# A change to a kernel

A Trainium2 kernel in raw Bass. Each change is traced through the code before it is run; then its result is given, and at the end why.

## The inputs

From the reference program:

~~~python
kernel_name = 'mk_seq_postln_d2_jaxref_r8_107ed4'
~~~

The reference program's inputs, by name, type and shape:

~~~text
L0_attn_x: float32 [16, 256, 128]
L0_attn_W_qkv: float32 [128, 384]
L0_attn_b_qkv: float32 [384]
L0_attn_W_proj: float32 [128, 128]
L0_attn_b_proj: float32 [128]
L0_ffn_q_nw: float32 [255, 128]
L0_ffn_q_nb: float32 [255]
L0_ffn_q_w1: float32 [256, 128, 16]
L0_ffn_q_b1: float32 [256, 16]
L0_ffn_q_w2: float32 [256, 16, 128]
L0_ffn_q_b2: float32 [256, 128]
L0_ffn_k_nw: float32 [255, 128]
L0_ffn_k_nb: float32 [255]
L0_ffn_k_w1: float32 [256, 128, 16]
L0_ffn_k_b1: float32 [256, 16]
L0_ffn_k_w2: float32 [256, 16, 128]
L0_ffn_k_b2: float32 [256, 128]
L0_ffn_v_nw: float32 [255, 128]
L0_ffn_v_nb: float32 [255]
L0_ffn_v_w1: float32 [256, 128, 16]
L0_ffn_v_b1: float32 [256, 16]
L0_ffn_v_w2: float32 [256, 16, 128]
L0_ffn_v_b2: float32 [256, 128]
L0_ffn_f_nw: float32 [255, 128]
L0_ffn_f_nb: float32 [255]
L0_ffn_f_w1: float32 [256, 128, 16]
L0_ffn_f_b1: float32 [256, 16]
L0_ffn_f_w2: float32 [256, 16, 128]
L0_ffn_f_b2: float32 [256, 128]
L1_attn_Wg: float32 [128, 128]
L1_attn_bg: float32 [128]
L1_attn_Wv: float32 [128, 128]
L1_attn_bv: float32 [128]
L1_attn_Wd: float32 [128, 128]
L1_attn_bd: float32 [128]
L1_ffn_Wqkv: float32 [6, 128, 3072]
L1_ffn_q_scale: float32 [6, 64]
L1_ffn_k_scale: float32 [6, 64]
L1_ffn_Wo: float32 [6, 1024, 128]
L1_ffn_ln_g: float32 [6, 128]
L1_ffn_ln_b: float32 [6, 128]
L1_ffn_W1: float32 [6, 128, 682]
L1_ffn_b1: float32 [6, 682]
L1_ffn_W2: float32 [6, 341, 128]
L1_ffn_b2: float32 [6, 128]
~~~

## The kernel

This version passes the check below. Parts that the changes do not touch are left out, as marked.

~~~python
from contextlib import ExitStack
import numpy as np
import concourse.bass as bass
from concourse import mybir
F32 = mybir.dt.float32
BF16 = mybir.dt.bfloat16
F32R = mybir.dt.float32r
U32 = mybir.dt.uint32
I32 = mybir.dt.int32
ALU = mybir.AluOpType
ACT = mybir.ActivationFunctionType
AX_X = mybir.AxisListType.X
SEQS = 16
T = 256
D = 128
# ... lines 16 to 21 left out
        def _(pool):
            for semaphore in semaphores[0::4]:
                pool.sem_clear(semaphore)
        @block.vector
        def _(dve):
            for semaphore in semaphores[1::4]:
                dve.sem_clear(semaphore)
        @block.scalar
        def _(act):
            for semaphore in semaphores[2::4]:
                act.sem_clear(semaphore)
        @block.sync
        def _(sp):
            for semaphore in semaphores[3::4]:
                sp.sem_clear(semaphore)
A_HEADS = 16
A_DH = D // A_HEADS
A_G = 4
A_GP = 8
# ... lines 41 to 46 left out
def causal_attention(nc, dram, X, rows_dram, ident):
    with ExitStack() as ctx:
        def sb(name, shape, dt=F32):
            return ctx.enter_context(nc.sbuf_tensor("a_" + name, shape, dt))
# ... lines 51 to 71 left out
        V = sb("V", [128, 2, 2, A_HEADS, 32])
        mx = sb("mx", [128, 2, A_HEADS])
# ... lines 74 to 78 left out
        rden = sb("rden", [128, 2, 2, 8])
# ... lines 80 to 88 left out
        banks = [ctx.enter_context(nc.psum_tensor(f"a_bank{i}", [128, 512], F32)) for i in range(8)]
# ... lines 90 to 94 left out
        def wait(eng, name, seq, per=1, part=None):
# ... lines 96 to 98 left out
        block = ctx.enter_context(nc.Block())
# ... lines 100 to 307 left out
        def _(act):
            act.wait_ge(s["bias_done"], 1)
            act.wait_ge(s["memset_done"], 5)
            def first_piece(k, job):
# ... lines 312 to 315 left out
                for g in range(2):
                    G = 2 * (job % 4) + g
# ... lines 318 to 320 left out
            def exponentials(p, was, job):
                if not live(p):
                    return
                i, j = SCORE_JOBS[job]
                wait(act, "st_done", p, jobs, job + 1)
                if job == 0:
                    wait(act, "pv_done", p - 2, 4)
                dst = PTb[:, was, i, :, :] if j == 0 else PTa[:, was, i, 2 * (j - 1):2 * j, :]
                nc.scalar.activation(dst.rearrange("p g t -> p (g t)"), banks[job % 4][:], ACT.Exp,
                                     scale=float(A_DH) ** -0.5).then_inc(s["pt_ready"], 1)
# ... lines 331 to 342 left out
            def residual(t):
                if not live(t):
                    return
                wait(act, "out_done", t)
                wait(act, "mean_done", t - 1)
                nc.scalar.activation(r[:], banks[7][:, 0:T], ACT.Identity, bias=p_bias[:, 0:1]).then_inc(s["r_ready"], 1)
# ... lines 349 to 420 left out
        def _(dve):
# ... lines 422 to 426 left out
            def rest_of(k, job):
# ... lines 428 to 434 left out
                for g in range(2):
                    G = 2 * (job % 4) + g
# ... lines 437 to 541 left out
def layouts_a(i):
# ... lines 543 to 547 left out
    bias = np.zeros((2, A_GP, 2, 8, A_DH), np.float32)
    bias[..., :n, :] = b[0:2]
    bias = bias.reshape(2, A_GP, 2, 64)
# ... lines 551 to 557 left out
def constants_a():
    late = np.triu(np.ones((128, 128), bool), 1)
# ... lines 560 to 565 left out
        for block, piece in enumerate(pieces):
# ... lines 567 to 571 left out
DEPTH = 8
LEAVES = 2 ** DEPTH
LW = 16
NG = 8
GT = SEQS * T // NG
CHUNKS = 32
CHUNK_LEAVES = LEAVES // CHUNKS
SLOTS = 64
SG = 4
SGROUPS = SLOTS // SG
NT = SEQS * T // 128
PIECES = 3
BROWS = CHUNK_LEAVES * (PIECES + 1)
# ... lines 585 to 591 stand in the diff
PIECES_EARLY = 20
BATCH = 2
NB = SEQS // BATCH
BT = BATCH * T
BTILES = BT // 128
def standardise(nc, dram, X, XN, ident):
    with ExitStack() as ctx:
        def sb(name, shape, dt=F32):
            return ctx.enter_context(nc.sbuf_tensor("n_" + name, shape, dt))
# ... lines 601 to 614 left out
        block = ctx.enter_context(nc.Block())
# ... lines 616 to 647 left out
        def _(act):
            act.wait_ge(s["memset_done"], 3)
            for b in range(NB):
                act.wait_ge(s["var_done"], b + 1)
                nc.scalar.activation(sd[:, b % 2, :], ps_var[:, b % 2, 0:BTILES], ACT.Sqrt).then_inc(s["sd_ready"], 1)
                act.wait_ge(s["sd_ready"], b + 1)
                if b >= 2:
                    act.wait_ge(s["inv_ready"], b - 1)
                nc.scalar.activation(root[:, b % 2, :], sd[:, b % 2, :], ACT.Sqrt, bias=eps[:, 0:1]).then_inc(s["root_ready"], 1)
        @block.gpsimd
        def _(pool):
            nc.gpsimd.memset(eps[:], 1e-5).then_inc(s["memset_done"], 1)
            nc.gpsimd.memset(mean_w[:], 1.0 / D).then_inc(s["memset_done"], 1)
            nc.gpsimd.memset(var_w[:], 1.0 / (D - 1)).then_inc(s["memset_done"], 1)
            for b in range(NB):
                pool.wait_ge(s["xc_ready"], b + 1)
                if b >= 3:
                    pool.wait_ge(s["var_done"], b - 2)
                nc.gpsimd.tensor_tensor(xsq[:, b % 3, :], xc[:, b % 4, :], xc[:, b % 4, :], ALU.mult).then_inc(s["xsq_ready"], 1)
        @block.vector
        def _(dve):
# ... lines 669 to 674 left out
            def inverse(b):
# ... lines 676 to 678 left out
                nc.vector.reciprocal(inv[:, b % 2, :], root[:, b % 2, :]).then_inc(s["inv_ready"], 1)
            def scaled(b):
                dve.wait_ge(s["spread_done"], b + 1)
                nc.vector.tensor_tensor(XN[:, BT * b:BT * b + BT], xc[:, b % 4, :], ps_inv[:, b % 2, :], ALU.mult).then_inc(s["xn_ready"], 1)
            for i in range(NB + 3):
                if i < NB:
                    centre(i)
                if 2 <= i < NB + 2:
# ... lines 687 to 693 stand in the diff
        def sb(name, shape, dt=F32):
            return ctx.enter_context(nc.sbuf_tensor(f"{tag}_{name}", shape, dt))
# ... lines 696 to 708 left out
        early = table[:, CHUNKS:2 * CHUNKS, :].rearrange("p c n -> p (c n)")
# ... lines 710 to 723 stand in the diff
        tiles_i = sb("tiles_i", [128, CHUNKS], I32)
# ... lines 725 to 728 left out
        pos_f = sb("pos_f", [128, NT])
# ... lines 730 to 736 stand in the diff
        chunk_sum = sb("chunk_sum", [1, SGROUPS])
        chunk_no = sb("chunk_no", [1, n_mod * SGROUPS], I32)
        rows = sb("rows", [128, NT, ROW])
# ... lines 740 to 742 left out
        xrow = sb("xrow", [128, SRING, WIDE, ROW])
        xT = sb("xT", [128, 2, SG * 128])
# ... lines 745 to 750 stand in the diff
        pl = ctx.enter_context(nc.psum_tensor(f"{tag}_ps_leaf", [128, 512], F32))
        ph = ctx.enter_context(nc.psum_tensor(f"{tag}_ps_hid", [128, 2, 512], F32))
        py = ctx.enter_context(nc.psum_tensor(f"{tag}_ps_y", [128, 512], F32))
        names = """consts_in nodes_in memset_done rows_done rows_ready bits_done bits_ready match_done onehot_ready
# ... lines 755 to 760 stand in the diff
        ctx.callback(clear_semaphores, nc, s)
        block = ctx.enter_context(nc.Block())
        consts = ((paths, "paths"), (not_rights, "not_rights"), (leaf_sel, "leaf_sel"), (later_rows, "later_rows"),
                  (slot_no, "slot_no"), (slot_power, "slot_power"), (ident_b, "ident_b"))
        n_steps = n_mod * SGROUPS
        def leaf_rows(m):
            first = CHUNK_LEAVES * PIECES
            return slice(32 * m, 32 * m + first), slice(32 * m + first, 32 * m + 32)
# ... lines 769 to 781 stand in the diff
            with eng.Fori(1, n_steps // UNROLL) as turn:
# ... lines 783 to 791 left out
        def _(sp):
# ... lines 793 to 801 left out
            def load_weights(m):
                name, _, half = modules[m]
                quarter = CHUNKS // 4
                for part in range(4):
                    at = CHUNKS * half + quarter * part
# ... lines 807 to 816 left out
            sp.wait_ge(s["bias_out"], 16 * 2 * PIECES * n_mod)
            load_weights(0)
            for m in range(n_mod):
                sp.dma_start(B[leaf_rows(m)[0], :, :], bias_dram[m].rearrange("c r n -> r c n")).then_inc(s["b_in"], 16)
            if n_mod > 1:
                load_weights(1)
            def load(k):
                m, first = divmod(k, SGROUPS // 2)
                if k >= SRING:
# ... lines 826 to 831 stand in the diff
                m, first = divmod(k, SGROUPS // 2)
                sp.wait_ge(s["y_ready"], 2 * k + 2)
                sp.dma_start(out_dram[m][128 * WIDE * first:128 * WIDE * (first + 1)].rearrange("(p j) c -> p j c", j=WIDE),
                             yrow[:, k % 2].rearrange("p (j c) -> p j c", j=WIDE)).then_inc(s[f"y_out{k % 2}"], 16)
# ... lines 836 to 842 left out
            def store_piece(n):
                sp.wait_ge(s["piece_split"], n + 1)
                sp.dma_start(parts_dram[n // W_CHUNKS, n % W_CHUNKS], pieces[:, n % PIECE_RING].rearrange("p a n -> p (a n)"))\
                    .then_inc(s[f"piece_out{n % PIECE_RING}"], 16)
                behind = n - PIECES_BEHIND + PIECE_RING
# ... lines 848 to 853 stand in the diff
                    store_piece(n)
# ... lines 855 to 865 left out
            for n in range(max(n_pieces - PIECE_RING, 0), n_pieces):
                turn, r = divmod(n, PIECE_RING)
# ... lines 868 to 874 stand in the diff
                for t in range(4):
                    at = 512 * k + 128 * t
                    mm = nc.tensor.transpose(rows_bank(k)[:, 128 * t:128 * t + 128], src[:, at:at + 128], ident[:])
# ... lines 878 to 884 stand in the diff
            def match(g, j):
                if g == 0 and j == 0:
                    pe.wait_ge(s["consts_in"], 16 * len(consts))
                pe.wait_ge(s["bits_ready"], 2 * g + 2)
                for half in range(2):
                    mm = nc.tensor.matmul(route_bank(g)[:, j, :], paths[:, half, 128 * j:128 * j + 128], bits[:, g % 2, half, :],
                                          start=half == 0, stop=half == 1)
                mm.then_inc(s["match_done"], 1)
            def token_onehots(g):
# ... lines 894 to 902 left out
            def counts(m, h):
# ... lines 904 to 915 left out
                part = oc_sets[:, m % 2, 16 * h:16 * h + 16, :].rearrange("p c t -> p (c t)")
# ... lines 917 to 947 left out
            def second(q, u, packed):
                pe.wait_ge(s["hm_ready"], q + 1)
                if not isinstance(q, int) or q >= 1:
                    pe.wait_ge(s["y_ready"], q)
                for j in range(SG):
                    cols = slice(128 * j, 128 * j + 128)
                    w = table[:, bass.ds(field(packed, j), 1), 128:256].rearrange("p o n -> p (o n)")
                    nc.tensor.matmul(py[:, cols], hm[:, u % 2, cols], w, start=j == 0, stop=False, skip_group_check=True)
                for j in range(SG):
                    cols = slice(128 * j, 128 * j + 128)
# ... lines 958 to 964 stand in the diff
                if g >= 2:
                    token_onehots(g - 2)
# ... lines 967 to 995 left out
            run(pe, step)
# ... lines 997 to 1002 stand in the diff
                    .then_inc(s["rows_ready"], 1)
            def match(g, j):
                act.wait_ge(s["match_done"], 2 * g + j + 1)
                if g == 0 and j == 0:
                    act.wait_ge(s["consts_in"], 16 * len(consts))
                if g >= 2:
                    act.wait_ge(s["oc_done"], g - 1)
                nc.scalar.activation(onehot[:, g % 2, j, :], route_bank(g)[:, j, :], ACT.Relu, bias=not_rights[:, j:j + 1])\
                    .then_inc(s["onehot_ready"], 1)
            def token_onehots(g):
                m, at = divmod(g, NG)
# ... lines 1014 to 1017 left out
                tiles = po[:, 0:4 * w].rearrange("p (t k) -> p t k", k=w)
# ... lines 1019 to 1021 left out
            def turned(q, u):
                act.wait_ge(s["xt_done"], q + 1)
                if not isinstance(q, int) or q >= 2:
                    act.wait_ge(s["hid_done"], q - 1)
                nc.scalar.activation(xT[:, u % 2, :], px[:], ACT.Copy).then_inc(s["xt_ready"], 1)
                if not isinstance(q, int) or q >= 4:
                    act.wait_ge(s["out_done"], q - 3)
                nc.scalar.activation(ohT[:, u, :], pl[0:BROWS, :], ACT.Copy).then_inc(s["oh_ready"], 1)
            def hidden(q, u):
# ... lines 1031 to 1033 left out
                nc.scalar.activation(hm[:, u % 2, :], ph[:, u % 2, :], act_func).then_inc(s["hm_ready"], 1)
            def outputs(q, u):
                act.wait_ge(s["out_done"], q + 1)
                k, odd = u // 2, u % 2
                if odd == 0 and (not isinstance(q, int) or q >= 4):
# ... lines 1039 to 1045 stand in the diff
                    match(g - 1, 0)
                    match(g - 1, 1)
# ... lines 1048 to 1061 left out
        def _(pool):
            nc.gpsimd.memset(ones_b[:], 1.0).then_inc(s["memset_done"], 1)
            nc.gpsimd.memset(ones_c[:], 1.0).then_inc(s["memset_done"], 1)
            nc.gpsimd.memset(restart[:], 1.0).then_inc(s["restart_set"], 1)
# ... lines 1066 to 1071 stand in the diff
                rest = bias_rest[:, m, :]
                nc.gpsimd.tensor_copy(bias_parts[:, m, 0, :], source).then_inc(s["bias_split"], 1)
                pool.wait_ge(s["bias_split"], 5 * m + 1)
                nc.gpsimd.tensor_tensor(rest, source, bias_parts[:, m, 0, :], ALU.subtract).then_inc(s["bias_split"], 1)
                pool.wait_ge(s["bias_split"], 5 * m + 2)
                nc.gpsimd.tensor_copy(bias_parts[:, m, 1, :], rest).then_inc(s["bias_split"], 1)
                pool.wait_ge(s["bias_split"], 5 * m + 3)
                nc.gpsimd.tensor_tensor(rest, rest, bias_parts[:, m, 1, :], ALU.subtract).then_inc(s["bias_split"], 1)
# ... lines 1080 to 1106 left out
            def after_part(n):
                q, part = divmod(n, 3)
# ... lines 1109 to 1127 left out
                pool.wait_ge(s[f"y_out{half}"], 16 * SGROUPS // 4 * n_mod)
            for m in range(n_mod - 1):
# ... lines 1130 to 1137 stand in the diff
                    dve.wait_ge(s["match_done"], 2 * g - 2)
                nc.vector.scalar_tensor_tensor(bits[:, g % 2, j, :], route_bank(g)[:, j, :], node_b[:, g // NG, j:j + 1],
                                               zero_row[:].to_broadcast([128, GT]), ALU.add, ALU.is_gt).then_inc(s["bits_ready"], 1)
            def places(m, h):
# ... lines 1142 to 1144 left out
                part = place[:, half, :].rearrange("p c t -> p (c t)")
# ... lines 1146 to 1192 left out
                nc.vector.tensor_reduce(chunk_sum[:], chunk_w[:].rearrange("p (g j) -> p g j", j=SG), AX_X, ALU.add).then_inc(s["chunk_ready"], 1)
                dve.wait_ge(s["chunk_ready"], 2 * m + 1)
                nc.vector.tensor_copy(chunk_no[:, SGROUPS * m:SGROUPS * m + SGROUPS], chunk_sum[:]).then_inc(s["chunk_ready"], 1)
                dve.wait_ge(s["chunk_ready"], 2 * m + 2)
            def slot_weights(m, q, u):
# ... lines 1198 to 1202 left out
                for j in range(SG):
                    nc.vector.tensor_copy(W1[:, u % 2, j, :], table[:, bass.ds(field(packed, j), 1), 0:128].rearrange("p o n -> p (o n)"))\
                        .then_inc(s["w1_ready"], 1)
# ... lines 1206 to 1212 stand in the diff
                if g == 1:
                    dve.wait_ge(s["consts_in"], 16 * len(consts))
                for m in range(last):
                    at = g - NG * m - NG
# ... lines 1217 to 1266 left out
            for m in range(n_mod if parts_dram is None else 0):
                dve.wait_ge(s[f"w_in{m}"], 64)
                first = SGROUPS // UNROLL * m
# ... lines 1270 to 1406 stand in the diff
            return ctx.enter_context(nc.sbuf_tensor(f"{tag}_{name}", shape, dt))
        mean_w = sb("mean_w", [128, 128])
# ... lines 1409 to 1416 left out
        ps_rstd = ctx.enter_context(nc.psum_tensor(f"{tag}_spread", [128, 2, 512], F32))
        names = "memset_done turned presum r_ready mean_done xc_ready xsq_ready var_done std_ready rstd_ready spread_done x_ready".split()
# ... lines 1419 to 1425 stand in the diff
            return X[:, BATCH * b:BATCH * b + BATCH, PAD:]
        def flat(t):
            return t.rearrange("p (s t) -> p s t", t=T)
        @block.sync
        def _(sp):
            if out is not None:
                for b in range(NB):
                    sp.wait_ge(s["x_ready"], b + 1)
                    sp.dma_start(out.rearrange("d (b t) -> d b t", t=T)[:, BATCH * b:BATCH * b + BATCH, :], pair(b)).then_inc(s_out, 16)
                sp.wait_ge(s_out, 16 * NB)
        @block.tensor
# ... lines 1437 to 1443 stand in the diff
                    mm = nc.tensor.transpose(ps_f[:, b % 2, 128 * t:128 * t + 128], F[:, BTILES * b + t, :], ident[:])
                mm.then_inc(s["turned"], 1)
# ... lines 1446 to 1476 left out
        def _(act):
# ... lines 1478 to 1483 left out
            def deviation(b):
# ... lines 1485 to 1487 left out
                nc.scalar.activation(std[:, b % 2, :], ps_var[:, b % 2, 0:BTILES], ACT.Sqrt, bias=eps[:, 0:1]).then_inc(s["std_ready"], 1)
# ... lines 1489 to 1493 left out
        @block.gpsimd
        def _(pool):
# ... lines 1496 to 1504 stand in the diff
                        pool.wait_ge(s["mean_done"], b - 2)
                        pool.wait_ge(s["xc_ready"], b - 2)
                    nc.gpsimd.tensor_tensor(flat(r[:, b % 3, :]), pair(b), flat(Y[:, BT * b:BT * b + BT]), ALU.add)\
                        .then_inc(s["r_ready"], 1)
        @block.vector
        def _(dve):
            def presummed(b):
                part = flat(Y[:, BT * b:BT * b + BT])
# ... lines 1513 to 1546 left out
def fast_feedforward_block(nc, dram, X, parts_dram, rows_dram, out_dram, scattered, gathered, arrived, bias_dram, ident):
    with ExitStack() as ctx:
        XN = ctx.enter_context(nc.sbuf_tensor("b_XN", [128, SEQS * T], F32))
        Q = ctx.enter_context(nc.sbuf_tensor("b_Q", [128, NT, D], F32))[:]
        table = ctx.enter_context(nc.sbuf_tensor("b_table", [128, 2 * CHUNKS, 256], F32))[:]
        pos = ctx.enter_context(nc.sbuf_tensor("b_pos", [128, 3, NT], U32))
        half = CHUNKS // 2
        K = table[:, 0:half, :].rearrange("p c (a d) -> p (c a) d", d=D)
        V = table[:, half:CHUNKS, :].rearrange("p c (a d) -> p (c a) d", d=D)
# ... lines 1556 to 1563 stand in the diff
    for m in "qkvf":
# ... lines 1565 to 1576 left out
        for leaf in range(CHUNK_LEAVES):
# ... lines 1578 to 1581 left out
def constants_b():
    paths = np.zeros((LEAVES, LEAVES), np.float32)
    for leaf in range(LEAVES):
# ... lines 1585 to 1590 left out
    leaf = np.arange(LEAVES)
# ... lines 1592 to 1608 left out
        def sb(name, shape, dt=F32):
            return ctx.enter_context(nc.sbuf_tensor("c_" + name, shape, dt))
# ... lines 1611 to 1629 left out
        block = ctx.enter_context(nc.Block())
# ... lines 1631 to 1635 left out
        def _(sp):
            for what, c in CHUNK_OF.items():
                sp.dma_start(W_parts[:, c, :, :].rearrange("p a n -> p (a n)"), parts_dram[0, c]).then_inc(s_w[what], 16)
# ... lines 1639 to 1766 left out
HEADS = 16
DH = 64
WIN = 32
INNER = HEADS * DH
HP = HEADS // 2
# ... lines 1772 to 1774 left out
HEAD_COLS = HP * DH
# ... lines 1776 to 1780 left out
def local_attention_layers(nc, dram, X, XM, W_parts, parts_dram, s_w):
    with ExitStack() as ctx:
        def sb(name, shape, dt=F32):
            return ctx.enter_context(nc.sbuf_tensor(name, shape, dt))
# ... lines 1785 to 1796 left out
        ident = sb("d_ident", [128, 128])
# ... lines 1798 to 1815 left out
        mx = sb("d_mx", [128, HEADS])
        P = sb("d_P", [128, HP, 2, DH])
        den = sb("d_den", [128, HEADS])
        rden = sb("d_rden", [128, HEADS])
        PT = sb("d_PT", [128, HP, 128])
        V = sb("d_V", [128, 2, 2, HEAD_COLS])
# ... lines 1822 to 1831 left out
        G = sb("d_G", [128, HCH, 128])
# ... lines 1833 to 1847 left out
        def wait(eng, name, t, ahead=0, per=1, part=None):
# ... lines 1849 to 1930 left out
        block = ctx.enter_context(nc.Block())
# ... lines 1932 to 2265 left out
            def exponentials(t):
                if not t.live:
                    return
                wait(act, "sc_ready", t)
                wait(act, "pt_done", t, -1)
                wait(act, "den_ready", t, -1)
                for odd in range(2):
                    ins = nc.scalar.activation(P[:, :, odd, :], sc[:, odd, :, :], ACT.Exp, scale=8.0)
                ins.then_inc(s["p_ready"], 1)
# ... lines 2275 to 2309 left out
            def normalised(t):
                if not t.live:
                    return
                if t.first:
                    act.wait_ge(s["vecs_n_in"], 16 * t.l + 16)
                wait(act, "xht_done", t)
                wait(act, "upa_done", t, -2)
                wait(act, "upg_done", t, -2)
                nc.scalar.activation(xn[:, t.par, :], centred_bank[:, 128:256], ACT.Identity, bias=vecs_n[:, 1:2], scale=vecs_n[:, 0:1]).then_inc(s["xn_ready"], 1)
# ... lines 2319 to 2558 left out
    scale = base[None, :] ** power[:, None]
    scale = np.concatenate([scale, scale], -1).astype(np.float32)
# ... lines 2561 to 2564 left out
        rows = slice(128 * par, 128 * par + 128)
# ... lines 2566 to 2573 left out
    tokens = np.arange(128)
    row_of = np.stack([tokens % WIN + np.where(tokens < WIN, WIN, 0), tokens % WIN])
    rows = np.tile((np.arange(2 * WIN)[:, None, None] == row_of[None]).astype(np.float32), (2, 1, 1)).astype(mybir.dt.np(BF16))
# ... lines 2577 to 2598 left out
def build(nc, dram, out):
    with ExitStack() as ctx:
        X = ctx.enter_context(nc.sbuf_tensor("X", [128, SEQS, STRIDE], F32))
        ident = ctx.enter_context(nc.sbuf_tensor("ident", [128, 128], F32))
# ... lines 2603 to 2607 left out
        with nc.Block() as block:
            @block.sync
            def _(sp):
                sp.dma_start(X[:, :, PAD:], dram["x"].rearrange("d (b t) -> d b t", t=T)).then_inc(s_in, 16)
                sp.dma_start(ident[:], dram["ident"]).then_inc(s_const, 16)
                sp.dma_start(C_W[:], dram["C_W"]).then_inc(s_const, 16)
                sp.dma_start(C_bias[:], dram["C_bias"]).then_inc(s_const, 16)
                sp.wait_ge(s_in, 16)
                sp.wait_ge(s_const, 48)
        rows_dram = [nc.dram_tensor(f"leaf_rows{n}", (SLOTS * 128, ROW), F32).ap() for n in range(3)]
# ... lines 2618 to 2624 stand in the diff
        fast_feedforward_block(nc, dram, X, parts_dram, rows_dram, out_dram, scattered, gathered, arrived, bias_dram, ident)
        X0 = ctx.enter_context(nc.sbuf_tensor("X0", [128, SEQS * T], F32))
        W_parts = ctx.enter_context(nc.sbuf_tensor("d_W_parts", [128, W_CHUNKS, 2, 512], F32))
        s_w = {what: ctx.enter_context(nc.semaphore(f"w_{what}_in")) for what in CHUNK_OF}
# ... lines 2629 to 2638 left out
    for part in (constants(), constants_a(), constants_b(), layouts_a(inputs), layouts_b(inputs), layouts_c(inputs),
                 layouts_d(inputs)):
        arrays.update(part)
    dram = {}
    for name, a in arrays.items():
        arrays[name] = a = np.ascontiguousarray(a)
        dram[name] = nc.dram_tensor(name + "_dram", a.shape, mybir.dt.from_np(a.dtype), kind="ExternalInput").ap()
    out = nc.dram_tensor("out_dram", (D, SEQS * T), F32, kind="ExternalOutput").ap()
# ... lines 2647 to 2649 left out
~~~

## The check

Each version is built for the chip and then run in the instruction-level simulator with its race detector on. The run must end, and the outputs must be finite and agree with the reference within bounds. A version can fail by a data race, a semaphore race, a deadlock, NaN or inf, wrong values, a read of memory that it has not written, or a refusal by the build. The simulator fills memory that was never written with NaN and refuses most reads of bytes that still belong to an earlier tile.

## Change 1, to the kernel above

~~~diff
--- before.py
+++ after.py
@@ -585,7 +585,7 @@
 ROW = D + BROWS // 2
 SRING = 2
 UNROLL = 4
-PARTS = 4
+LANES = 3
 WIDE = 2 * SG
 PIECE_RING = 7
 PIECES_BEHIND = 2
@@ -687,7 +687,7 @@
                     inverse(i - 2)
                 if i >= 3:
                     scaled(i - 3)
-def routed_feed_forwards(nc, dram, src, modules, act_func, rows_dram, out_dram, scattered, gathered, bias_dram, table, pos, ident, parts_dram=None):
+def routed_feed_forwards(nc, dram, src, modules, act_func, rows_dram, out_dram, scattered, gathered, bias_dram, table, pos, ident, parts_dram=None, attention=None):
     with ExitStack() as ctx:
         n_mod = len(modules)
         tag = modules[0][0]
@@ -710,14 +710,10 @@
         bias_rows = early[:, 0:512 * n_mod].rearrange("p (m n) -> p m n", n=512)
         bias_rest = early[:, 512 * n_mod:1024 * n_mod].rearrange("p (m n) -> p m n", n=512)
         late = table[:, 0:CHUNKS, :].rearrange("p c n -> p (c n)")
-        bias_parts = late[:, 0:n_mod * PIECES * 256].bitcast(BF16).rearrange("p (m c n) -> p m c n", c=PIECES, n=512)
+        parts_home = late[:, 0:n_mod * PIECES * 256] if attention is None else early[:, 1024 * n_mod:n_mod * (1024 + PIECES * 256)]
+        bias_parts = parts_home.bitcast(BF16).rearrange("p (m c n) -> p m c n", c=PIECES, n=512)
         pieces = late[:, 1024:1024 + 1024 * PIECE_RING].rearrange("p (r a n) -> p r a n", a=2, n=512)
         n_pieces = 0 if parts_dram is None else LAYERS * W_CHUNKS
-        spare = modules[0][1].rearrange("p t d -> p (t d)")
-        nodes = spare[:, 0:LEAVES * n_mod].rearrange("p (m n) -> p m n", n=LEAVES)
-        place = spare[:, 1024:2048].rearrange("p (c t) -> p c t", t=NT)
-        bits = spare[:, 2048:3072].bitcast(BF16).rearrange("p (b j t) -> p b j t", j=2, t=GT)
-        onehot = spare[:, 3072:4096].bitcast(BF16).rearrange("p (b j t) -> p b j t", j=2, t=GT)
         sets = min(n_mod, 2)
         oc_sets = sb("oc", [128, sets, CHUNKS, NT], BF16)
         mod8_sets = sb("mod8", [128, sets, NT, BROWS], BF16)
@@ -730,7 +726,6 @@
         pos_i = sb("pos_i", [128, NT], U32)
         pos_row = sb("pos_row", [128, NT], U32)
         pos_slot = sb("pos_slot", [128, NT], U32)
-        passed = place[0:1].rearrange("p c t -> p (c t)").bitcast(BF16).rearrange("p (s c) -> p s c", c=CHUNKS)
         chunk_f = sb("chunk_f", [1, SLOTS])
         chunk_at = sb("chunk_at", [1, SLOTS])
         chunk_w = sb("chunk_w", [1, SLOTS])
@@ -745,6 +740,28 @@
         ohT = sb("ohT", [BROWS, 4, SG * 128], BF16)
         hm = sb("hm", [128, 2, SG * 128])
         yrow = sb("yrow", [128, 2, WIDE * 128])
+        if attention is None:
+            spare = modules[0][1].rearrange("p t d -> p (t d)")
+            nodes_home, place_home, bits_home = spare[:, 0:LEAVES * n_mod], spare[:, 1024:2048], spare[:, 2048:4096]
+        else:
+            spare = xrow[:].rearrange("p s j c -> p (s j c)")
+            nodes_home, place_home = spare[:, 0:LEAVES * n_mod], spare[:, LEAVES * n_mod:LEAVES * n_mod + 1024]
+            bits_home = yrow[:].rearrange("p a n -> p (a n)")
+        nodes = nodes_home.rearrange("p (m n) -> p m n", n=LEAVES)
+        place = place_home.rearrange("p (c t) -> p c t", t=NT)
+        passed = place[0:1].rearrange("p c t -> p (c t)").bitcast(BF16).rearrange("p (s c) -> p s c", c=CHUNKS)
+        bits = bits_home[:, 0:1024].bitcast(BF16).rearrange("p (b j t) -> p b j t", j=2, t=GT)
+        onehot = bits_home[:, 1024:2048].bitcast(BF16).rearrange("p (b j t) -> p b j t", j=2, t=GT)
+        if attention is not None:
+            Q, K, V, v_dram, v_landed = attention
+            homes = rows[:].rearrange("p t c -> p (t c)")
+            QK = homes[:, 0:1024].rearrange("p (b n) -> p b n", b=2)
+            P, Pn, PT = (homes[:, at:at + 1024].rearrange("p (b t k) -> p b t k", b=2, t=2) for at in (1024, 2048, 3072))
+            mx = sb("mx", [128, 2, 2])
+            nm = sb("nm", [128, 2, 2])
+            den = sb("den", [128, 2, 2])
+            rden = sb("rden", [128, 2, 2])
+            scale = float(D) ** -0.5
         pp = ctx.enter_context(nc.psum_tensor(f"{tag}_ps_route", [128, 2, 512], F32))
         po = ctx.enter_context(nc.psum_tensor(f"{tag}_ps_onehot", [128, 512], F32))
         px = ctx.enter_context(nc.psum_tensor(f"{tag}_ps_x", [128, 512], F32))
@@ -755,6 +772,9 @@
             oc_done oc_ready cnt_done before_ready place_ready count_ready row_ready small restart_set tiles_ready chunk_ready pos_ready mod_ready
             in0 in1 w_in0 w_in1 w_in2 bias_in bias_split bias_out b_in mask_in w1_ready b_ready xt_done xt_ready oh_ready hid_done hm_ready
             out_done y_ready y_out0 y_out1 gate_pool""".split()
+        if attention is not None:
+            names += """att_turned att_qk att_scores att_max att_negated att_exp att_inverse att_norm att_wturned att_weights
+                att_out att_sum""".split()
         if n_pieces:
             names += ["piece_cut", "piece_split"] + [f"piece_{way}{r}" for way in ("in", "out") for r in range(PIECE_RING)]
         s = {n: ctx.enter_context(nc.semaphore(f"{tag}_{n}")) for n in names}
@@ -769,13 +789,16 @@
         n_groups = n_mod * NG
         last = n_mod - 1
         def route_bank(g):
-            return ph if g % 2 else pp
+            return ph if g % 2 and attention is None else pp
         def count_banks(m, h):
             if m == last:
                 return (pp[:, 0, :], pp[:, 1, :]) if h == 0 else (po[:], pp[:, 0, :])
             return (px[:], pl[:]) if h == 0 else (py[:], px[:])
         def rows_bank(k):
             return pl if k % 2 else px
+        def group_at(i, behind):
+            g, odd = divmod(i - 5 - behind, 2)
+            return g if odd == 0 and 0 <= g < NG else None
         def run(eng, step):
             for q in range(UNROLL):
                 step(q, q)
@@ -826,6 +849,8 @@
                     sp.wait_ge(s["xt_done"], 2 * (k - SRING) + 2)
                 if first == 0:
                     sp.wait_ge(scattered[m], 16 * NT)
+                    if attention is not None:
+                        sp.wait_ge(s["chunk_ready"], 2 * n_mod)
                 sp.dma_start(xrow[:, k % SRING], rows_dram[m][128 * WIDE * first:128 * WIDE * (first + 1)].rearrange("(p j) c -> p j c", j=WIDE))\
                     .then_inc(s[f"in{k % SRING}"], 16)
             def store(k):
@@ -848,6 +873,8 @@
                 if n >= PIECES_BEHIND and behind < n_pieces:
                     load_piece(behind)
             if n_pieces:
+                if attention is not None:
+                    sp.wait_ge(s["att_out"], SEQS)
                 for n in range(PIECE_RING):
                     load_piece(n)
                 for n in range(PIECES_EARLY):
@@ -868,7 +895,42 @@
                 sp.wait_ge(s[f"piece_out{r}"], 16 * turn + 16)
         @block.tensor
         def _(pe):
-            pe.wait_ge(s["nodes_in"], 48 * n_mod)
+            if attention is None:
+                pe.wait_ge(s["nodes_in"], 48 * n_mod)
+            def queries_keys_turned(k):
+                if k >= 1:
+                    pe.wait_ge(s["att_qk"], k)
+                for n, tokens in enumerate((Q, K)):
+                    for t in range(2):
+                        at = 256 * n + 128 * t
+                        mm = nc.tensor.transpose(px[:, at:at + 128], tokens[:, 2 * k + t, :], ident[:])
+                mm.then_inc(s["att_turned"], 1)
+            def scores(k):
+                pe.wait_ge(s["att_qk"], k + 1)
+                if k >= 2:
+                    pe.wait_ge(s["att_exp"], 2 * k - 2)
+                    pe.wait_ge(s["att_max"], k - 1)
+                for t in range(2):
+                    mm = nc.tensor.matmul(ph[:, k % 2, T * t:T * t + T], QK[:, k % 2, 128 * t:128 * t + 128], QK[:, k % 2, 256:512],
+                                          start=True, stop=True)
+                mm.then_inc(s["att_scores"], 1)
+            def weights_turned(k):
+                pe.wait_ge(s["att_norm"], 2 * k + 2)
+                if k >= 1:
+                    pe.wait_ge(s["att_weights"], k)
+                for tq in range(2):
+                    for tk in range(2):
+                        at = T * tk + 128 * tq
+                        mm = nc.tensor.transpose(pl[:, at:at + 128], Pn[:, k % 2, tq, 128 * tk:128 * tk + 128], ident[:])
+                mm.then_inc(s["att_wturned"], 1)
+            def attend(k):
+                pe.wait_ge(s["att_weights"], k + 1)
+                wait_landed(pe, v_landed, 2 * k + 2)
+                if k >= 2:
+                    pe.wait_ge(s["att_sum"], k - 1)
+                for t in range(2):
+                    mm = nc.tensor.matmul(py[:, T * (k % 2):T * (k % 2) + T], V[:, 2 * k + t, :], PT[:, k % 2, t, :], start=t == 0, stop=t == 1)
+                mm.then_inc(s["att_out"], 1)
             def build_rows(k):
                 if k >= 2:
                     pe.wait_ge(s["rows_ready"], k - 1)
@@ -878,7 +940,13 @@
                 mm.then_inc(s["rows_done"], 1)
             def route_bits(g, j):
                 m = g // NG
-                if g >= 2:
+                if attention is not None:
+                    if g == 0 and j == 0:
+                        pe.wait_ge(s["nodes_in"], 48 * n_mod)
+                    pe.wait_ge(s["att_sum"], 2 * g + 2)
+                    if g >= 1:
+                        pe.wait_ge(s["onehot_ready"], 2 * g - 1 + j)
+                elif g >= 2:
                     pe.wait_ge(s["onehot_ready"], 2 * g - 3 + j)
                 nc.tensor.matmul(route_bank(g)[:, j, :], nodes[:, m, 128 * j:128 * j + 128], src[:, (g % NG) * GT:(g % NG + 1) * GT],
                                  start=True, stop=True).then_inc(s["bits_done"], 1)
@@ -958,7 +1026,25 @@
                     mm = nc.tensor.matmul(py[:, cols], ohT[:, u, cols], B_slot[:, u, j, 128:256], start=False, stop=j == SG - 1,
                                           skip_group_check=True)
                 mm.then_inc(s["out_done"], 1)
-            for g in range(n_groups + 2):
+            if attention is not None:
+                for i in range(SEQS + 6):
+                    if i < SEQS:
+                        queries_keys_turned(i)
+                    if 1 <= i < SEQS + 1:
+                        scores(i - 1)
+                    if 2 <= i < SEQS + 2:
+                        weights_turned(i - 2)
+                    if 3 <= i < SEQS + 3:
+                        attend(i - 3)
+                    if group_at(i, 1) is not None:
+                        match(group_at(i, 1), 0)
+                        match(group_at(i, 1), 1)
+                    if group_at(i, 2) is not None:
+                        token_onehots(group_at(i, 2))
+                    if group_at(i, 0) is not None:
+                        route_bits(group_at(i, 0), 0)
+                        route_bits(group_at(i, 0), 1)
+            for g in range(n_groups + 2 if attention is None else 0):
                 if g < n_groups:
                     route_bits(g, 0)
                     route_bits(g, 1)
@@ -997,6 +1083,23 @@
         @block.scalar
         def _(act):
             w = CHUNKS + BROWS
+            def queries_keys_turned(k):
+                act.wait_ge(s["att_turned"], k + 1)
+                if k >= 2:
+                    act.wait_ge(s["att_scores"], k - 1)
+                nc.scalar.activation(QK[:, k % 2, :], px[:], ACT.Copy).then_inc(s["att_qk"], 1)
+            def exponentials(k):
+                act.wait_ge(s["att_negated"], k + 1)
+                if k >= 2:
+                    act.wait_ge(s["att_norm"], 2 * k - 2)
+                for t in range(2):
+                    nc.scalar.activation(P[:, k % 2, t, :], ph[:, k % 2, T * t:T * t + T], ACT.Exp, bias=nm[:, k % 2, t:t + 1],
+                                         scale=scale, accum_out=den[:, k % 2, t:t + 1]).then_inc(s["att_exp"], 1)
+            def weights_turned(k):
+                act.wait_ge(s["att_wturned"], k + 1)
+                if k >= 2:
+                    act.wait_ge(s["att_out"], k - 1)
+                nc.scalar.activation(PT[:, k % 2].rearrange("p a t -> p (a t)"), pl[:], ACT.Copy).then_inc(s["att_weights"], 1)
             def rows_taken(k):
                 act.wait_ge(s["rows_done"], k + 1)
                 nc.scalar.activation(rows[:, 4 * k:4 * k + 4, 0:D], rows_bank(k)[:].rearrange("p (t d) -> p t d", d=D), ACT.Copy)\
@@ -1039,7 +1142,20 @@
                     quad = q // UNROLL if isinstance(q, int) else (q - u) // UNROLL
                     act.wait_ge(s[f"y_out{k}"], 16 * quad)
                 nc.scalar.activation(yrow[:, k, 512 * odd:512 * odd + 512], py[:], ACT.Copy).then_inc(s["y_ready"], 1)
-            for g in range(1, n_groups + 2):
+            if attention is not None:
+                for i in range(SEQS + 6):
+                    if i < SEQS:
+                        queries_keys_turned(i)
+                    if 1 <= i < SEQS + 1:
+                        exponentials(i - 1)
+                    if 2 <= i < SEQS + 2:
+                        weights_turned(i - 2)
+                    if group_at(i, 1) is not None:
+                        match(group_at(i, 1), 0)
+                        match(group_at(i, 1), 1)
+                    if group_at(i, 2) is not None:
+                        token_onehots(group_at(i, 2))
+            for g in range(1, n_groups + 2 if attention is None else 1):
                 if g >= 2:
                     token_onehots(g - 2)
                 if g < n_groups + 1:
@@ -1066,6 +1182,8 @@
             pool.wait_ge(s["restart_set"], 1)
             nc.gpsimd.memset(restart[:, :, 0:1], 0.0).then_inc(s["memset_done"], 1)
             nc.gpsimd.memset(zero_row[:], 0.0).then_inc(s["memset_done"], 1)
+            if attention is not None:
+                gather_rows(nc, V, v_dram, pos, 2, v_landed, s["att_turned"], 2)
             pool.wait_ge(s["bias_in"], 16 * n_mod)
             for m in range(n_mod):
                 source = bias_rows[:, m, :]
@@ -1130,8 +1248,30 @@
                 pool.wait_ge(gathered[m], 16 * NT)
         @block.vector
         def _(dve):
-            dve.wait_ge(s["memset_done"], 4)
-            dve.wait_ge(s["nodes_in"], 48 * n_mod)
+            if attention is None:
+                dve.wait_ge(s["memset_done"], 4)
+                dve.wait_ge(s["nodes_in"], 48 * n_mod)
+            def maxima(k):
+                dve.wait_ge(s["att_scores"], k + 1)
+                if k >= 2:
+                    dve.wait_ge(s["att_exp"], 2 * k - 2)
+                nc.vector.tensor_reduce(mx[:, k % 2], ph[:, k % 2, :].rearrange("p (t k) -> p t k", t=2), AX_X, ALU.max)\
+                    .then_inc(s["att_max"], 1)
+                dve.wait_ge(s["att_max"], k + 1)
+                nc.vector.tensor_scalar(nm[:, k % 2], mx[:, k % 2], -scale, None, ALU.mult).then_inc(s["att_negated"], 1)
+            def normalised(k):
+                dve.wait_ge(s["att_exp"], 2 * k + 2)
+                nc.vector.reciprocal(rden[:, k % 2], den[:, k % 2]).then_inc(s["att_inverse"], 1)
+                dve.wait_ge(s["att_inverse"], k + 1)
+                if k >= 2:
+                    dve.wait_ge(s["att_wturned"], k - 1)
+                for t in range(2):
+                    nc.vector.tensor_scalar(Pn[:, k % 2, t, :], P[:, k % 2, t, :], rden[:, k % 2, t:t + 1], None, ALU.mult)\
+                        .then_inc(s["att_norm"], 1)
+            def residual(k):
+                dve.wait_ge(s["att_out"], k + 1)
+                part = src[:, k * T:(k + 1) * T]
+                nc.vector.tensor_tensor(part, part, py[:, T * (k % 2):T * (k % 2) + T], ALU.add).then_inc(s["att_sum"], 1)
             def route_bits(g, j):
                 dve.wait_ge(s["bits_done"], 2 * g + j + 1)
                 if g >= 2:
@@ -1206,7 +1346,21 @@
                     leaf = (packed >> 6 * j) & (CHUNKS - 1)
                     nc.vector.tensor_copy(B_slot[:, u, j, :], B[32 * m:32 * m + 32, bass.ds(leaf, 1), :].rearrange("p o n -> p (o n)"))\
                         .then_inc(s["b_ready"], 1)
-            for g in range(n_groups + 1):
+            if attention is not None:
+                for i in range(SEQS + 6):
+                    if 1 <= i < SEQS + 1:
+                        maxima(i - 1)
+                        normalised(i - 1)
+                    if 3 <= i < SEQS + 3:
+                        residual(i - 3)
+                    if i == 5:
+                        dve.wait_ge(s["memset_done"], 4)
+                        dve.wait_ge(s["nodes_in"], 48 * n_mod)
+                    if group_at(i, 0) is not None:
+                        route_bits(group_at(i, 0), 0)
+                        route_bits(group_at(i, 0), 1)
+                dve.wait_ge(s["consts_in"], 16 * len(consts))
+            for g in range(n_groups + 1 if attention is None else 0):
                 if g < n_groups:
                     route_bits(g, 0)
                     route_bits(g, 1)
@@ -1270,137 +1424,17 @@
                 with dve.Fori(max(first, 1), first + SGROUPS // UNROLL) as turn:
                     for u in range(UNROLL):
                         slot_weights(m, turn * UNROLL + u, u)
-def gather_rows(nc, target, source, pos, m, arrived):
+def wait_landed(eng, landed, tiles):
+    for lane in range(LANES):
+        eng.wait_ge(landed[lane], 16 * len(range(lane, tiles, LANES)))
+def gather_rows(nc, target, source, pos, m, landed, readers, tiles):
     for t in range(NT):
+        if t >= LANES:
+            nc.gpsimd.wait_ge(landed[t % LANES], 16 * (t // LANES))
+        if t % tiles == 0 and t >= 2 * tiles:
+            nc.gpsimd.wait_ge(readers, t // tiles - 1)
         nc.gpsimd.indirect_dma_start(target[:, t, :], None, source, bass.IndirectOffsetOnAxis(ap=pos[:, m, t:t + 1], axis=0))\
-            .then_inc(arrived[t // (NT // PARTS)], 16)
-def leaf_attention(nc, XN, Q, K, V, v_dram, pos, v_arrived, ident):
-    with ExitStack() as ctx:
-        def sb(name, shape, dt=F32):
-            return ctx.enter_context(nc.sbuf_tensor("t_" + name, shape, dt))
-        QK = sb("QK", [128, 2, 512])
-        mx = sb("mx", [128, 2, 2])
-        nm = sb("nm", [128, 2, 2])
-        P = sb("P", [128, 2, 2, T])
-        den = sb("den", [128, 2, 2])
-        rden = sb("rden", [128, 2, 2])
-        Pn = sb("Pn", [128, 2, 2, T])
-        PT = sb("PT", [128, 2, 2, T])
-        ps_qk = ctx.enter_context(nc.psum_tensor("t_qk", [128, 2, 512], F32))
-        ps_s = ctx.enter_context(nc.psum_tensor("t_s", [128, 2, 512], F32))
-        ps_t = ctx.enter_context(nc.psum_tensor("t_t", [128, 2, 512], F32))
-        ps_o = ctx.enter_context(nc.psum_tensor("t_o", [128, 2, 512], F32))
-        names = "tq_done qk_ready s_done mx_ready nm_ready p_ready rden_ready pn_ready pt_done pt_ready o_done y_ready".split()
-        s = {n: ctx.enter_context(nc.semaphore("t_" + n)) for n in names}
-        ctx.callback(clear_semaphores, nc, s)
-        scale = float(D) ** -0.5
-        block = ctx.enter_context(nc.Block())
-        @block.gpsimd
-        def _(pool):
-            gather_rows(nc, V, v_dram, pos, 2, v_arrived)
-            for part in range(PARTS):
-                pool.wait_ge(v_arrived[part], 16 * NT // PARTS)
-        @block.tensor
-        def _(pe):
-            def turned(k):
-                if k >= 2:
-                    pe.wait_ge(s["qk_ready"], k - 1)
-                for n, rows in enumerate((Q, K)):
-                    for t in range(2):
-                        at = 256 * n + 128 * t
-                        mm = nc.tensor.transpose(ps_qk[:, k % 2, at:at + 128], rows[:, 2 * k + t, :], ident[:])
-                mm.then_inc(s["tq_done"], 1)
-            def scores(k):
-                pe.wait_ge(s["qk_ready"], k + 1)
-                if k >= 2:
-                    pe.wait_ge(s["p_ready"], 2 * k - 2)
-                    pe.wait_ge(s["mx_ready"], k - 1)
-                for t in range(2):
-                    mm = nc.tensor.matmul(ps_s[:, k % 2, T * t:T * t + T], QK[:, k % 2, 128 * t:128 * t + 128], QK[:, k % 2, 256:512],
-                                          start=True, stop=True)
-                mm.then_inc(s["s_done"], 1)
-            def weights_turned(k):
-                pe.wait_ge(s["pn_ready"], 2 * k + 2)
-                if k >= 2:
-                    pe.wait_ge(s["pt_ready"], k - 1)
-                for tq in range(2):
-                    for tk in range(2):
-                        at = T * tk + 128 * tq
-                        mm = nc.tensor.transpose(ps_t[:, k % 2, at:at + 128], Pn[:, k % 2, tq, 128 * tk:128 * tk + 128], ident[:])
-                mm.then_inc(s["pt_done"], 1)
-            def attend(k):
-                pe.wait_ge(s["pt_ready"], k + 1)
-                pe.wait_ge(v_arrived[k * PARTS // SEQS], 16 * NT // PARTS)
-                if k >= 2:
-                    pe.wait_ge(s["y_ready"], k - 1)
-                for t in range(2):
-                    mm = nc.tensor.matmul(ps_o[:, k % 2, 0:T], V[:, 2 * k + t, :], PT[:, k % 2, t, :], start=t == 0, stop=t == 1)
-                mm.then_inc(s["o_done"], 1)
-            for i in range(SEQS + 3):
-                if i < SEQS:
-                    turned(i)
-                if 1 <= i < SEQS + 1:
-                    scores(i - 1)
-                if 2 <= i < SEQS + 2:
-                    weights_turned(i - 2)
-                if i >= 3:
-                    attend(i - 3)
-        @block.scalar
-        def _(act):
-            def turned(k):
-                act.wait_ge(s["tq_done"], k + 1)
-                if k >= 2:
-                    act.wait_ge(s["s_done"], k - 1)
-                nc.scalar.activation(QK[:, k % 2, :], ps_qk[:, k % 2, :], ACT.Copy).then_inc(s["qk_ready"], 1)
-            def exponentials(k):
-                act.wait_ge(s["nm_ready"], k + 1)
-                if k >= 2:
-                    act.wait_ge(s["pn_ready"], 2 * k - 2)
-                for t in range(2):
-                    nc.scalar.activation(P[:, k % 2, t, :], ps_s[:, k % 2, T * t:T * t + T], ACT.Exp, bias=nm[:, k % 2, t:t + 1],
-                                         scale=scale, accum_out=den[:, k % 2, t:t + 1]).then_inc(s["p_ready"], 1)
-            def weights_turned(k):
-                act.wait_ge(s["pt_done"], k + 1)
-                if k >= 2:
-                    act.wait_ge(s["o_done"], k - 1)
-                nc.scalar.activation(PT[:, k % 2].rearrange("p a t -> p (a t)"), ps_t[:, k % 2, :], ACT.Copy).then_inc(s["pt_ready"], 1)
-            for i in range(SEQS + 2):
-                if i < SEQS:
-                    turned(i)
-                if 1 <= i < SEQS + 1:
-                    exponentials(i - 1)
-                if i >= 2:
-                    weights_turned(i - 2)
-        @block.vector
-        def _(dve):
-            def maxima(k):
-                dve.wait_ge(s["s_done"], k + 1)
-                if k >= 2:
-                    dve.wait_ge(s["p_ready"], 2 * k - 2)
-                nc.vector.tensor_reduce(mx[:, k % 2], ps_s[:, k % 2, :].rearrange("p (t k) -> p t k", t=2), AX_X, ALU.max)\
-                    .then_inc(s["mx_ready"], 1)
-                dve.wait_ge(s["mx_ready"], k + 1)
-                nc.vector.tensor_scalar(nm[:, k % 2], mx[:, k % 2], -scale, None, ALU.mult).then_inc(s["nm_ready"], 1)
-            def normalised(k):
-                dve.wait_ge(s["p_ready"], 2 * k + 2)
-                nc.vector.reciprocal(rden[:, k % 2], den[:, k % 2]).then_inc(s["rden_ready"], 1)
-                dve.wait_ge(s["rden_ready"], k + 1)
-                if k >= 2:
-                    dve.wait_ge(s["pt_done"], k - 1)
-                for t in range(2):
-                    nc.vector.tensor_scalar(Pn[:, k % 2, t, :], P[:, k % 2, t, :], rden[:, k % 2, t:t + 1], None, ALU.mult)\
-                        .then_inc(s["pn_ready"], 1)
-            def residual(k):
-                dve.wait_ge(s["o_done"], k + 1)
-                part = XN[:, k * T:(k + 1) * T]
-                nc.vector.tensor_tensor(part, part, ps_o[:, k % 2, 0:T], ALU.add).then_inc(s["y_ready"], 1)
-            for i in range(SEQS + 3):
-                if 1 <= i < SEQS + 1:
-                    maxima(i - 1)
-                if 1 <= i < SEQS + 1:
-                    normalised(i - 1)
-                if i >= 3:
-                    residual(i - 3)
+            .then_inc(landed[t % LANES], 16)
 def add_and_norm(nc, dram, X, Y, tag, ident, leaf=None, out=None, s_out=None):
     with ExitStack() as ctx:
         def sb(name, shape, dt=F32):
@@ -1419,7 +1453,7 @@
         s = {n: ctx.enter_context(nc.semaphore(f"{tag}_{n}")) for n in names}
         ctx.callback(clear_semaphores, nc, s)
         if leaf is not None:
-            F, f_dram, pos, f_arrived = leaf
+            F, f_dram, pos, f_landed = leaf
             ps_f = ctx.enter_context(nc.psum_tensor(f"{tag}_f", [128, 2, 512], F32))
         block = ctx.enter_context(nc.Block())
         def pair(b):
@@ -1437,7 +1471,7 @@
         def _(pe):
             pe.wait_ge(s["memset_done"], 2)
             def turned(b):
-                pe.wait_ge(f_arrived[b * PARTS // NB], 16 * NT // PARTS)
+                wait_landed(pe, f_landed, BTILES * (b + 1))
                 if b >= 2:
                     pe.wait_ge(s["r_ready"], b - 1)
                 for t in range(BTILES):
@@ -1496,9 +1530,8 @@
             nc.gpsimd.memset(eps[:], 1e-5).then_inc(s["memset_done"], 1)
             nc.gpsimd.memset(mean_w[:], 1.0 / D).then_inc(s["memset_done"], 1)
             if leaf is not None:
-                gather_rows(nc, F, f_dram, pos, 0, f_arrived)
-                for part in range(PARTS):
-                    pool.wait_ge(f_arrived[part], 16 * NT // PARTS)
+                gather_rows(nc, F, f_dram, pos, 0, f_landed, s["turned"], BTILES)
+                wait_landed(pool, f_landed, NT)
             else:
                 for b in range(NB):
                     if b >= 3:
@@ -1556,8 +1589,8 @@
         standardise(nc, dram, X, XN, ident)
         routed_feed_forwards(nc, dram, XN, [("q", Q, 1), ("k", K, 0), ("v", V, 1)], ACT.Relu, rows_dram, out_dram,
                              scattered[0:3], gathered, bias_dram[0:3], table, pos, ident)
-        leaf_attention(nc, XN, Q, K, V, out_dram[2], pos, arrived[0], ident)
-        routed_feed_forwards(nc, dram, XN, [("f", Q, 1)], ACT.Gelu, rows_dram, out_dram, scattered[3:], gathered, bias_dram[3:], table, pos, ident, parts_dram)
+        routed_feed_forwards(nc, dram, XN, [("f", Q, 1)], ACT.Gelu, rows_dram, out_dram, scattered[3:], gathered, bias_dram[3:], table, pos, ident,
+                             parts_dram, (Q, K, V, out_dram[2], arrived[0]))
         add_and_norm(nc, dram, X, XN, "l", ident, leaf=(Q, out_dram[0], pos, arrived[1]))
 def layouts_b(i):
     out = {}
@@ -2618,7 +2651,7 @@
         out_dram = [nc.dram_tensor(f"leaf_out{n}", (SLOTS * 128, D), F32).ap() for n in range(3)]
         scattered = [ctx.enter_context(nc.semaphore(f"leaf_scattered_{name}")) for name in "qkvf"]
         gathered = [ctx.enter_context(nc.semaphore(f"leaf_gathered_{name}")) for name in "qk"]
-        arrived = [[ctx.enter_context(nc.semaphore(f"leaf_arrived_{name}{part}")) for part in range(PARTS)] for name in "vf"]
+        arrived = [[ctx.enter_context(nc.semaphore(f"leaf_arrived_{name}{lane}")) for lane in range(LANES)] for name in "vf"]
         bias_dram = [nc.dram_tensor(f"leaf_bias_{name}", (CHUNKS, CHUNK_LEAVES * PIECES, 256), BF16).ap() for name in "qkvf"]
         parts_dram = nc.dram_tensor("projection_parts", (LAYERS, W_CHUNKS, 128, 1024), F32).ap()
         causal_attention(nc, dram, X, rows_dram, ident)
~~~

### Trace

1. Hunks in order.
- `PARTS = 4` becomes `LANES = 3`; `routed_feed_forwards` gains `attention`.
- With attention, `bias_parts` moves to `early[:, 1024:1792]`; `nodes` and `place` move into `xrow`, `bits` and `onehot` into `yrow`.
- `QK`, `P`, `Pn`, `PT` alias `rows`; `mx`, `nm`, `den`, `rden` and twelve `att_*` semaphores are new.
- `route_bank` is always `pp` with attention; `group_at` places routing groups.
- SP: `load` waits on `chunk_ready`; piece loads wait on `att_out`.
- PE, ACT, DVE: attention stages on `px`, `ph`, `pl`, `py`, interleaved with routing.
- Pool: `gather_rows` of V, on three lanes, with a `readers` wait.
- `leaf_attention` is removed; `add_and_norm` uses `wait_landed`.

2. PSUM banks. `pp` 2, `po` 1, `px` 1, `pl` 1, `ph` 2, `py` 1: eight, unchanged. The old function gave each stage two banks, indexed `k % 2`. Now `px` and `pl` are single banks, and `py` is one bank of 512 fp32 columns split by `T * (k % 2)`.

3. `px`. PE writes trip k after `att_qk >= k`, so ACT's copy of k-1 is complete; ACT reads after `att_turned >= k + 1`. For k=1: wait 1; k=15: wait 15. The tightened wait closes it.

4. `pl`. `weights_turned(k)` on PE waits `att_weights >= k` for k>=1; ACT reads after `att_wturned >= k + 1`. Writer and reader alternate strictly.

5. `ph`. Bank `k % 2`. PE waits `att_exp >= 2k-2` and `att_max >= k-1`, both readers of k-2. Can DVE and ACT read one bank together? `exponentials(k)` waits `att_negated >= k + 1`, which follows `att_max >= k + 1`, and `maxima(k)` waits `att_exp >= 2k-2`. They do not overlap.

6. `py`. `attend(k)` writes `py[:, T * (k % 2):T * (k % 2) + T]` on 128 partitions: columns 0:256 for even k, 256:512 for odd k, 2 KiB in total, one bank. `residual(k)` reads the same half after `att_out >= k + 1` and increments `att_sum`. The PE guard is `if k >= 2: pe.wait_ge(s["att_sum"], k - 1)`, which covers `residual(k-2)` only. Is `attend(k)` ordered after `residual(k-1)` by some other chain?
- PE runs `attend(1)` at i=4. Its waits: `att_weights >= 2`, landed tiles, no `att_sum` wait as k<2. Earlier in i=4, `weights_turned(2)` waits `att_norm >= 6`, from `normalised(2)`.
- DVE's i=3 order is `maxima(2)`, `normalised(2)`, `residual(0)`. So `att_norm >= 6` is reached before `residual(0)` issues and says nothing about it.
- `scores(3)` at i=4 waits `att_max >= 2`, which is `maxima(1)`, earlier still.
- `att_weights >= 2` comes from ACT's `weights_turned(1)` at ACT's i=3, after `exponentials(2)` with `att_negated >= 3` (`maxima(2)`) and `att_norm >= 2`. Nothing there follows `residual(0)`.
- `att_qk >= 4` is ACT's i=3 first copy, which waits only on PE counts.
So `attend(1)` writing columns 256:512 is unordered with `residual(0)` reading columns 0:256.

7. Middle and last trips of `py`. k=8 at i=11: wait `att_sum >= 7` covers `residual(6)`; `att_norm >= 20` is `normalised(9)` at DVE i=10, just ahead of `residual(7)`. `route_bits(2, ·)` at i=9 waits `att_sum >= 6`, older again. k=15 at i=18: wait 14, while `residual(14)` gives 15. The gap recurs on every trip. The Trainium skill, "PSUM — Partial Sum Buffer", states that a TensorE write and a VectorE read on one bank and quadrant collide even at disjoint columns, and that PSUM is to be guarded by bank, not by address. In the removed code `ps_o[:, k % 2, 0:T]` put the two parities in separate banks, where `k - 1` sufficed. Here it is a bank conflict. The timing makes the overlap plausible too: `residual(0)` issues right after `normalised(2)`, and the PE has only four transposes between that same count and `attend(1)`.

8. Accumulation in `py`. `start=t == 0` clears bits over the bank, not data; each group ends before the next starts, as matmuls run in program order. The other half's values survive, so no wrong sum arises this way.

9. `pp` as the only route bank. `route_bits(g, j)` waits `onehot_ready >= 2g-1+j`: g=1, j=0 gives 1, ACT's `match(0, 0)` reading bank 0; j=1 gives 2. `match` waits `bits_ready >= 2g+2`, after DVE read both banks. `att_sum >= 2g+2` covers the `src` columns: GT=512, two sequences; g=7 needs 16, reached at DVE i=18, before PE's i=19. Last group: `token_onehots(7)` at i=21 = SEQS+5, inside the range. No cycle at g=0: DVE does `residual(1)` at i=4, PE needs it at i=5.

10. Aliases. `rows` holds 32 × 144 = 4608 words (BROWS=32, ROW=144); homes end at 4096. `xrow` holds 2×8×144 = 2304 words against 256+1024; `yrow` holds 2048, exactly `bits` plus `onehot`. V is `table[:, 16:32]`, K is `table[:, 0:16]`; `pieces` covers words 1024:8192 of `late`, hence SP's `att_out >= 16`, which also follows the last K transpose. `bias_parts` now lies in `early`, clear of K and V. `load` waits `chunk_ready >= 2` before overwriting `place` and `nodes`. `rows_taken` overwrites the homes after `rows_done`, which PE raises after `attend(15)`; the wait on weights landing over `early` is the printed `bias_out` line. The lines that run `build_rows` and `counts` after the loop are left out.

11. Gather lanes. Tile t waits `landed[t % 3] >= 16 * (t // 3)`, so one DMA is in flight per lane. The Trainium skill, "DMA: Bandwidth & Descriptors", warns that two DMAs in flight on one semaphore can fill each other's count. `wait_landed(pe, v_landed, 2)` at k=0 waits 16, 16, 0: thresholds at whole DMAs, and lane 0's next DMA issues only after 16 is seen. k=15: 176, 176, 160, matching 11, 11, 10 tiles. The `readers` wait at t=4 needs `att_turned >= 1`, at t=30 needs 14; `queries_keys_turned(14)` at i=14 follows `attend(10)`, needing 22 tiles. In `add_and_norm`, t=8 needs `turned >= 1` (4 tiles), t=28 needs 6 (24 tiles). No deadlock. The removed Pool wait on V is replaced by `attend(15)` seeing all 32 tiles.

12. Operands. The residual takes one PSUM input; Pool touches SBUF and DRAM only; transposes are fp32 into fp32 banks. Small buffers keep their old waits under new names, each written before its first read.

13. Forecast. The rewrites of `px`, `pl` and `pp` had their waits tightened; `py` did not. The missing order between `attend(1)` and `residual(0)` exists on every schedule, is first met at i=4, and repeats to k=15. No earlier fault shows in the printed lines. The run is expected to stop on a PSUM bank conflict in `py`; a pass would need a detector that checks bytes only and no overlap in time.

Verdict before the run: it fails with a data race (chance of passing: 17 in 100).

### Result

The version failed with a data race.

~~~text
PsumBankConflict: PSUM bank conflict (core 0): PE WRITE(f_ps_y) and the earlier DVE READ(f_ps_y) both use PSUM bank 7, partitions 0-31, and nothing orders them: the earlier instruction is DVE instruction #1384 and engine PE is only synchronized with DVE instructions through #1383.
Prior Instruction I-10276 : DVE TensorTensor wait:S[f_att_out]>=1 out=[dt.float32@b_XN_set:[[4096, 128], [1, 256]]] in=[dt.float32@b_XN_set:[[4096, 128], [1, 256]], dt.float32@f_ps_y_set:[[512, 128], [1, 256]]] op=AluOpType.add  update:S[f_att_sum]++1
Current Instruction I-8362 :  PE Matmult wait:S[leaf_arrived_v2]>=16 out=[dt.float32@f_ps_y_set+256:[[512, 128], [1, 256]]] in=[dt.float32@f_rows_set+3584:[[4608, 128], [1, 256]], dt.float32@b_table_set+4352:[[16384, 128], [1, 128]]] start_tensor_calc=True stop_tensor_calc=False tile_size=(128, 128) tile_position=(0, 0) 
~~~

## Trying a fix

Step 6 found it: DVE #1384 is `residual(0)`, reading `f_ps_y` columns 0:256 in bank 7; the PE write at `f_ps_y_set+256` is `attend(1)`. The halves share that bank, so `attend(k)` must wait for `residual(k-1)`, from k=1. Order through #1383 misses it.

~~~diff
--- before.py
+++ after.py
@@ -927,6 +927,6 @@
                 pe.wait_ge(s["att_weights"], k + 1)
                 wait_landed(pe, v_landed, 2 * k + 2)
-                if k >= 2:
-                    pe.wait_ge(s["att_sum"], k - 1)
+                if k >= 1:
+                    pe.wait_ge(s["att_sum"], k)
                 for t in range(2):
                     mm = nc.tensor.matmul(py[:, T * (k % 2):T * (k % 2) + T], V[:, 2 * k + t, :], PT[:, k % 2, t, :], start=t == 0, stop=t == 1)
~~~

Every `attend(k)` now follows the last read of `py`, at k=1 and at k=15 alike. No cycle: `residual(k-1)` runs at DVE i=k+2, before that trip's routing, and needs only PE work through i=k+2, while `attend(k)` is at i=k+3. The threshold 15 is reachable. The remaining risk is a second fault in the piece loads, aliases or left-out lines, which this early stop may have hidden. Chance of passing: 77 in 100.

The patched version passed the check.

The pass confirms that this wait was the only fault the check met; the patched version was not run on a chip. It cures the fault: the overlap of `attend(k)` with `residual(k-1)` that it rules out is the bank conflict itself. `attend(0)` has no such wait and no earlier attention read to follow. "needs only PE work" is false: `normalised(k+1)` also waits for ACT's `att_exp`. There is still no cycle: `exponentials(k+1)` is at ACT's i=k+2, and no printed wait up to it needs `attend(k)`. The printed code shows no other place to mend.

## Why change 1 failed

The Trainium skill, "PSUM — Partial Sum Buffer", decides the case: two engines on one bank and quadrant collide even at disjoint columns. Before the change, `ps_o[:, k % 2, 0:T]` gave the two parities separate banks, so a wait for the reader of k-2 sufficed. A chip would be harmed whenever the two accesses overlap in time (not run): that page reports `PSUM_COLLISION`, status 1004, and mostly wrong data for the colliding reader.

The trace in hindsight. The forecast was right. Step 6 decided it by showing that no wait orders the two accesses, and step 7 supplied the bank rule. One slip in step 11: "`queries_keys_turned(14)` at i=14 follows `attend(10)`" for `att_turned >= 14`; the order named holds for trip 14, but that count comes from `queries_keys_turned(13)` at i=13, which follows `attend(9)`, needing 20 tiles. The no-deadlock finding stands. Step 10 rested in part on left-out lines, those that run `build_rows` and `counts` after the loop, as it says itself. The result settles step 13's doubt: for these two instructions, of two engines in PSUM, the detector checks by bank, not by bytes. The patched version, changed in that one wait, clears the aliases and gather lanes in the simulator only. The trace named no second fault.

To carry over. When a double-buffered PSUM tensor shrinks from two banks to two column halves of one bank, check that each trip's first matmul is ordered, by a wait or a chain of waits, after the read of the previous trip and not only after that of the trip two back, since engines collide by bank and quadrant rather than by address.
